# A change to a kernel

A Trainium2 kernel in Tile. Each change is traced through the code before it is run; then its result is given, and at the end why.

## The reference

~~~python
import numpy as np
import jax
import jax.numpy as jnp
def _softmax(x, axis=-1):
    return jax.nn.softmax(x, axis=axis)
def _gelu(x):
    return jax.nn.gelu(x, approximate=True)
def _silu(x):
    return jax.nn.silu(x)
def _sigmoid(x):
    return jax.nn.sigmoid(x)
def _layernorm(x, axis=-1, eps=1e-05):
    m = jnp.mean(x, axis=axis, keepdims=True)
    v = jnp.var(x, axis=axis, keepdims=True)
    return (x - m) / jnp.sqrt(v + eps)
def _scatter_add(tgt, idx, src, axis=0):
    return tgt.at[idx].add(src)
def _segment_sum(src, seg, n):
    return jax.ops.segment_sum(src, seg, n)
kernel_name = 'mk_adaln_ffn_d1_seqx_r4_e85548'
def setup_inputs(seed: int=0):
    np.random.seed(seed)
    _w = jnp.asarray
    def _rec_inputs():
        import jax
        import jax.numpy as jnp
        _rk = jax.random.key(seed)
        x = 7.971e-05 + 1 * jax.random.normal(jax.random.fold_in(_rk, 1), (16, 256, 256), jnp.float32)
        _lenS = 256 - jax.random.randint(jax.random.fold_in(_rk, 7), (16,), 0, max(1, 256 // 4) + 1, jnp.int32)
        _lenS2 = 256 - jax.random.randint(jax.random.fold_in(_rk, 8), (16,), 0, max(1, 256 // 4) + 1, jnp.int32)
        itok_B_0_6 = jax.random.randint(jax.random.fold_in(_rk, 11), (16,), 0, 7, jnp.int32)
        return (x, itok_B_0_6)
    x, itok_B_0_6 = _rec_inputs()
    def _L0_cond_setup():
        import jax, jax.numpy as jnp
        import numpy as np
        N_PROFILES = 8
        HIDDEN = 256
        BOTTLENECK = 128
        EPS = 1e-05
        key = jax.random.key(seed)
        ks = jax.random.split(key, 8)
        B, S, H, K, P = (16, 512, HIDDEN, BOTTLENECK, N_PROFILES)
        down_w = jax.random.normal(ks[0], (P, H, K), dtype=jnp.float32) * (1.0 / np.sqrt(H))
        down_b = jax.random.normal(ks[1], (P, K), dtype=jnp.float32) * 0.01
        up_w = jax.random.normal(ks[2], (P, K, H), dtype=jnp.float32) * (1.0 / np.sqrt(K))
        up_b = jax.random.normal(ks[3], (P, H), dtype=jnp.float32) * 0.01
        ln_g = jnp.ones((P, H), dtype=jnp.float32)
        ln_b = jnp.zeros((P, H), dtype=jnp.float32)
        hidden = jax.random.normal(ks[4], (B, S, H), dtype=jnp.float32)
        profile_ids = jax.random.randint(ks[5], (B,), 0, P)
        return {'hidden': hidden, 'profile_ids': profile_ids, 'down_w': down_w, 'down_b': down_b, 'up_w': up_w, 'up_b': up_b, 'ln_g': ln_g, 'ln_b': ln_b}
    _L0_cond_all = _L0_cond_setup()
    _L0_cond_in = {k: v for k, v in _L0_cond_all.items() if k in ('down_w', 'down_b', 'up_w', 'up_b', 'ln_g', 'ln_b')}
    del _L0_cond_all
    def _L0_ffn_setup():
        import jax, jax.numpy as jnp
        import numpy as np
        TOP_K = 2
        def _mlp(x, w1, b1, w2, b2):
            h = jax.nn.gelu(jnp.einsum('bsd,di->bsi', x, w1) + b1)
            return jnp.einsum('bsi,id->bsd', h, w2) + b2
        key = jax.random.key(seed)
        ks = jax.random.split(key, 8)
        B, S, D, I, E = (2, 512, 256, 1024, 8)
        s_in = 1.0 / np.sqrt(D)
        s_mid = 1.0 / np.sqrt(I)
        return {'x': jax.random.normal(ks[0], (B, S, D), jnp.float32), 'gate_w': jax.random.normal(ks[1], (D, E), jnp.float32) * s_in, 'gate_b': jnp.zeros((E,), jnp.float32), 'sh_w1': jax.random.normal(ks[2], (D, I), jnp.float32) * s_in, 'sh_b1': jnp.zeros((I,), jnp.float32), 'sh_w2': jax.random.normal(ks[3], (I, D), jnp.float32) * s_mid, 'sh_b2': jnp.zeros((D,), jnp.float32), 'ew1': jax.random.normal(ks[4], (E, D, I), jnp.float32) * s_in, 'eb1': jnp.zeros((E, I), jnp.float32), 'ew2': jax.random.normal(ks[5], (E, I, D), jnp.float32) * s_mid, 'eb2': jnp.zeros((E, D), jnp.float32)}
    _L0_ffn_all = _L0_ffn_setup()
    _L0_ffn_in = {k: v for k, v in _L0_ffn_all.items() if k in ('gate_w', 'gate_b', 'sh_w1', 'sh_b1', 'sh_w2', 'sh_b2', 'ew1', 'eb1', 'ew2', 'eb2')}
    del _L0_ffn_all
    return {'x': x, 'itok_B_0_6': itok_B_0_6, 'L0_cond_down_w': _L0_cond_in['down_w'], 'L0_cond_down_b': _L0_cond_in['down_b'], 'L0_cond_up_w': _L0_cond_in['up_w'], 'L0_cond_up_b': _L0_cond_in['up_b'], 'L0_cond_ln_g': _L0_cond_in['ln_g'], 'L0_cond_ln_b': _L0_cond_in['ln_b'], 'L0_ffn_gate_w': _L0_ffn_in['gate_w'], 'L0_ffn_gate_b': _L0_ffn_in['gate_b'], 'L0_ffn_sh_w1': _L0_ffn_in['sh_w1'], 'L0_ffn_sh_b1': _L0_ffn_in['sh_b1'], 'L0_ffn_sh_w2': _L0_ffn_in['sh_w2'], 'L0_ffn_sh_b2': _L0_ffn_in['sh_b2'], 'L0_ffn_ew1': _L0_ffn_in['ew1'], 'L0_ffn_eb1': _L0_ffn_in['eb1'], 'L0_ffn_ew2': _L0_ffn_in['ew2'], 'L0_ffn_eb2': _L0_ffn_in['eb2']}
def reference(x, itok_B_0_6, L0_cond_down_w, L0_cond_down_b, L0_cond_up_w, L0_cond_up_b, L0_cond_ln_g, L0_cond_ln_b, L0_ffn_gate_w, L0_ffn_gate_b, L0_ffn_sh_w1, L0_ffn_sh_b1, L0_ffn_sh_w2, L0_ffn_sh_b2, L0_ffn_ew1, L0_ffn_eb1, L0_ffn_ew2, L0_ffn_eb2):
    import jax
    import jax.numpy as jnp
    def _L0_cond_ref(hidden, profile_ids, down_w, down_b, up_w, up_b, ln_g, ln_b):
        import jax, jax.numpy as jnp
        import numpy as np
        N_PROFILES = 8
        HIDDEN = 256
        BOTTLENECK = 128
        EPS = 1e-05
        Wd = down_w[profile_ids]
        bd = down_b[profile_ids][:, None]
        Wu = up_w[profile_ids]
        bu = up_b[profile_ids][:, None]
        g = ln_g[profile_ids][:, None]
        b = ln_b[profile_ids][:, None]
        z = jax.nn.relu(jnp.einsum('bsh,bhk->bsk', hidden, Wd) + bd)
        y = hidden + jnp.einsum('bsk,bkh->bsh', z, Wu) + bu
        mu = jnp.mean(y, axis=-1, keepdims=True)
        var = jnp.mean(jnp.square(y - mu), axis=-1, keepdims=True)
        return (y - mu) * jax.lax.rsqrt(var + EPS) * g + b
    def _L0_ffn_ref(x, gate_w, gate_b, sh_w1, sh_b1, sh_w2, sh_b2, ew1, eb1, ew2, eb2):
        import jax, jax.numpy as jnp
        import numpy as np
        TOP_K = 2
        def _mlp(x, w1, b1, w2, b2):
            h = jax.nn.gelu(jnp.einsum('bsd,di->bsi', x, w1) + b1)
            return jnp.einsum('bsi,id->bsd', h, w2) + b2
        E = ew1.shape[0]
        router_probs = jax.nn.softmax(jnp.einsum('bsd,de->bse', x, gate_w) + gate_b, axis=-1)
        expert_values, expert_indices = jax.lax.top_k(router_probs, k=TOP_K)
        expert_values = expert_values / (jnp.sum(expert_values, axis=-1, keepdims=True) + 1e-09)
        h = jax.nn.gelu(jnp.einsum('bsd,edi->bsei', x, ew1) + eb1)
        all_outputs = jnp.einsum('bsei,eid->bsed', h, ew2) + eb2
        one_hot = jax.nn.one_hot(expert_indices, E, dtype=x.dtype)
        weights_E = (one_hot * expert_values[..., None]).sum(axis=2)
        moe_out = jnp.einsum('bse,bsed->bsd', weights_E, all_outputs)
        return x + _mlp(x, sh_w1, sh_b1, sh_w2, sh_b2) + moe_out
    x = x + _L0_ffn_ref(_L0_cond_ref(x, itok_B_0_6, L0_cond_down_w, L0_cond_down_b, L0_cond_up_w, L0_cond_up_b, L0_cond_ln_g, L0_cond_ln_b), L0_ffn_gate_w, L0_ffn_gate_b, L0_ffn_sh_w1, L0_ffn_sh_b1, L0_ffn_sh_w2, L0_ffn_sh_b2, L0_ffn_ew1, L0_ffn_eb1, L0_ffn_ew2, L0_ffn_eb2)
    return x
_drawn_inputs = setup_inputs
def setup_inputs(seed=0):
    import zlib
    import numpy as np
    out = dict(_drawn_inputs(seed))
    spreads = {'L0_cond_ln_g': (1.0, 0.2),
     'L0_cond_ln_b': (0.0, 0.1),
     'L0_ffn_gate_b': (0.0, 0.1),
     'L0_ffn_sh_b1': (0.0, 0.1),
     'L0_ffn_sh_b2': (0.0, 0.1),
     'L0_ffn_eb1': (0.0, 0.339),
     'L0_ffn_eb2': (0.0, 0.1)}
    factors = {'L0_cond_down_b': 3.595, 'L0_cond_up_b': 3.505}
    for name, (base, spread) in spreads.items():
        noise = np.random.default_rng([zlib.crc32(name.encode()), seed]).standard_normal(out[name].shape)
        drawn = base * np.exp(spread * noise) if base else spread * noise
        out[name] = jnp.asarray(drawn.astype(out[name].dtype))
    for name, factor in factors.items():
        out[name] = (out[name] * factor).astype(out[name].dtype)
    return out
~~~

## The kernel

This version passes the check below. Parts that the changes do not touch are left out, as marked.

~~~python
from contextlib import ExitStack, nullcontext
import concourse.bass as bass
import concourse.tile as tile
from concourse import mybir
from concourse.bass import ds
from concourse.masks import make_identity
from concourse._compat import with_exitstack
F32 = mybir.dt.float32
F16 = mybir.dt.float16
BF16 = mybir.dt.bfloat16
I32 = mybir.dt.int32
AF = mybir.ActivationFunctionType
ALU = mybir.AluOpType
AX = mybir.AxisListType
PSUM = bass.MemoryType.PSUM
DRAM = bass.MemoryType.DRAM
P = 128
NB = 16
S = 256
D = 256
FF = 1024
E = 8
NT = NB * S
NTILE = NT // P
NC = FF // P
KC = D // P
BLK = 256
NFULL = 24
NPER = NFULL // 3
NHALF = 13
SURE = 5
POS_F = 2 * E
POS_H = POS_F + 2 * NFULL
NPOS = POS_H + NHALF
NV = E * NT + (NPOS - POS_F) * P
NBUF = 3
GRPS = (4, 4, 4, 4, 4, 4, 4, 4)
G0 = tuple(sum(GRPS[:g]) for g in range(len(GRPS) + 1))
TG = 1024
P0_AT = 5
RATIO = 1.3
N_ACT = 8
N_TAB = 3
TINY = 75
N_AHEAD = 16
ALT = (3, 5, 7)
SCAT = 2
HALF_AT = (3, 7, 11, 15, 19)
O_W1 = 0
O_W2 = 2 * KC * FF
WCOLS = O_W2 + 2 * NC * D
TAILF = 11 + D
EXP_MASK = 0x7F800000
S_BITS = float((127 + 14 + 127) << 23)
R_BITS = float(14 << 23)
ROOT_S_BITS = float(204 << 23)
ROOT_R_BITS = float(50 << 23)
LN_EPS = 1e-5
RSQRT_SEED = float(0x5F3759DF)
@with_exitstack
def adapter_moe_kernel(
    ctx: ExitStack,
    tc: tile.TileContext,
    x: bass.AP,
    xT: bass.AP,
    ids: bass.AP,
    adp: bass.AP,
    rows: bass.AP,
    lngb: bass.AP,
    gate_w: bass.AP,
    gate_b: bass.AP,
    ew: bass.AP,
    eb2: bass.AP,
    sb2: bass.AP,
    out: bass.AP,
):
    nc = tc.nc
    keep = ctx.enter_context(tc.tile_pool(name="keep", bufs=1))
    hp = ctx.enter_context(tc.tile_pool(name="hp", bufs=2))
    dp = ctx.enter_context(tc.tile_pool(name="dp", bufs=1, space=DRAM))
    ps_a = ctx.enter_context(tc.tile_pool(name="ps_a", bufs=3, space=PSUM))
    ps_y = ctx.enter_context(tc.tile_pool(name="ps_y", bufs=2, space=PSUM))
    ps_t = ctx.enter_context(tc.tile_pool(name="ps_t", bufs=3, space=PSUM))
    scr = dp.tile([E, P, WCOLS], F16, tag="scr", name="scr")
    scrt = dp.tile([E, P, TAILF], F32, tag="scrt", name="scrt")
    xrow = dp.tile([NT, 2 * D], F16, tag="xrow", name="xrow")
    idx = dp.tile([NV, 1], I32, tag="idx", name="idx")
    yrow = dp.tile([2 * NT + NV, D], F32, tag="yrow", name="yrow")
    def const(shape, dt, name):
        return keep.tile(shape, dt, tag=name, name=name)
    base = const([P, NTILE, D], F32, "base")
    xlnT = const([P, NB, 2, KC, S], F16, "xlnT")
    wsh = const([P, WCOLS], F16, "wsh")
    tsh = const([P, 11], F32, "tsh")
    L = const([P, NTILE, E], F32, "L")
    oh = const([P, 2, NTILE, E], F32, "oh")
    m1 = const([P, NTILE], F32, "m1")
    sli = const([P, 2, NTILE], I32, "sli")
    tst = [const([P, TAILF], F32, f"tst{i}") for i in range(NBUF)]
    ident = const([P, P], F16, "ident")
    make_identity(nc, ident)
    def pow2_scales(m, s_bits, r_bits):
        n = m.shape[1]
        e = hp.tile([P, n], I32, tag=f"p2e{n}", name=f"p2e{n}")
        nc.vector.tensor_scalar(m, m, 1e-18, None, ALU.max)
        nc.vector.tensor_scalar(e, m.bitcast(I32), EXP_MASK, None, ALU.bitwise_and)
        nc.vector.tensor_scalar(s_bits.bitcast(I32), e, -1.0, S_BITS, ALU.mult, ALU.add)
        nc.vector.tensor_scalar(r_bits.bitcast(I32), e, R_BITS, None, ALU.subtract)
    def pow2_root_scales(v, s_bits, r_bits):
        n = v.shape[1]
        e = hp.tile([P, n], I32, tag=f"p2e{n}", name=f"p2e{n}")
        nc.vector.tensor_scalar(v, v, 1e-36, None, ALU.max)
        nc.vector.tensor_scalar(
            e, v.bitcast(I32), 24, 23, ALU.logical_shift_right, ALU.logical_shift_left
        )
        nc.vector.tensor_scalar(s_bits.bitcast(I32), e, -1.0, ROOT_S_BITS, ALU.mult, ALU.add)
        nc.vector.tensor_scalar(r_bits.bitcast(I32), e, ROOT_R_BITS, None, ALU.add)
    def allmax(dst, src):
        nc.gpsimd.partition_all_reduce(dst, src, P, bass.bass_isa.ReduceOp.max)
    ids_sb = const([1, NB], I32, "ids_sb")
    gw32 = const([P, KC, E], F32, "gw32")
    gb_t = const([P, 32], F32, "gb_t")
# ... lines 123 to 150 left out
    def anchor(ins):
        pooled[:] = [getattr(ins, "ins", ins)]
    def rsqrt(pool, r, var, n):
        V = nc.vector
        t = pool.tile([P, n], F32, tag=f"rs_t{n}", name="rs_t")
        a = pool.tile([P, n], F32, tag=f"rs_a{n}", name="rs_a")
# ... lines 157 to 162 left out
        for _ in range(3):
# ... lines 164 to 172 left out
    def halves(w):
        return w[:, O_W1 : O_W1 + 2 * KC * FF], w[:, O_W2 : O_W2 + 2 * NC * D]
    def mlp_steps(xin, w, tail, evac, nt=2, act_hi=False, hh=None):
        n_tok = nt * P
        if hh is None:
            hh = hp.tile([P, 2, NC, BLK], F16, tag="hh", name="hh")
# ... lines 179 to 181 left out
        def g1(c):
            if c % 4 == 0:
                st["h"] = hp.tile([P, 4, BLK], F32, tag="h32", name="h32")
            h32 = st["h"]
            pa = ps_a.tile([P, BLK], F32, tag="pa", name="pa")
# ... lines 187 to 202 left out
            if c % 4 == 3:
                hi = hh[:, 0, c - 3 : c + 1, 0:n_tok]
                h4 = h32[:, :, 0:n_tok]
                if act_hi:
                    nc.scalar.activation(hi, h4, AF.Copy, scale=tail[:, 9:10])
                else:
                    nc.vector.tensor_scalar(hi, h4, tail[:, 9:10], None, ALU.mult)
                later.append(
                    lambda: nc.vector.scalar_tensor_tensor(
                        hh[:, 1, c - 3 : c + 1, 0:n_tok], h4, tail[:, 9:10], hi,
# ... lines 213 to 215 left out
        def g2(c):
            if c == 0:
                st["py"] = ps_y.tile([P, 2, D], F32, tag="py", name="py")
            py = st["py"]
            t = c // 4
            seq = [
                (hl, wl, k)
                for k in range((c % 4) * 2, (c % 4) * 2 + 2)
                for hl, wl in ((0, 0), (0, 1), (1, 0))
            ]
            for i, (hl, wl, k) in enumerate(seq):
                mm = nc.tensor.matmul(
                    py[:, t, :],
                    hh[:, hl, k, t * P : (t + 1) * P],
                    w2[:, wl, k, :],
                    start=c % 4 == 0 and i == 0,
                    stop=c % 4 == 3 and i == len(seq) - 1,
                )
                last_mm[:] = [getattr(mm, "ins", mm)]
            if c == 4 * nt - 1:
                later.append(lambda: evac(py))
        return g1, g2, nt
    pend = []
    last_mm = []
    later = []
    def settle(n):
        for f in later[:n]:
            f()
        del later[:n]
    def unit_steps(unit):
        g1, g2, nt = unit
        prev, pn = pend.pop() if pend else (None, 0)
        pend.append((g2, nt))
        for c in range(NC):
            n = len(later)
            g1(c)
            settle(n)
            yield
            if pn == 2 or (pn == 1 and c % 2):
                n = len(later)
                prev(c if pn == 2 else c // 2)
                settle(n)
                if c == NC - 1:
                    settle(9)
                yield
    def run_unit(unit):
        for _ in unit_steps(unit):
            pass
    def flush():
        g2, nt = pend.pop()
        settle(9)
        for c in range(4 * nt):
            g2(c)
        settle(9)
    def shared_unit(b, act_hi=False):
        def evac(py):
            dst = base[:, 2 * b : 2 * b + 2, :]
            nc.vector.scalar_tensor_tensor(dst, py, tsh[:, 10:11], dst, ALU.mult, ALU.add)
        return mlp_steps(xlnT[:, b], halves(wsh), tsh, evac, act_hi=act_hi)
    wst = []
    scaled = []
    evacuated = []
    junk = [xlnT[:, NB - 2 : NB].rearrange("p b l k s -> p (b l k s)")]
    def alloc_wst(pool):
        i = len(wst)
        wst.append(pool.tile([P, WCOLS], F16, tag=f"wst{i}", name=f"wst{i}", bufs=1))
    def prep_half(e, h):
        n = 2056 - 8 * h
        if e in ALT:
            o = 2 * 1024 + h * 2 * 2056
            t = xlnT.rearrange("p b l k s -> p (b l k s)")[:, o : o + 2 * n].bitcast(F32)
        else:
            t = wp.tile([P, 2056], F32, tag="wf", name="wf", bufs=2)
        nc.sync.dma_start(t[:, 0:n], ew[e, :, h * 2056 : h * 2056 + n])
        return t
    def prep_load(e):
        return [prep_half(e, h) for h in range(2)]
    class Prep:
        def __init__(self, e, wf):
            self.e, self.wf = e, wf
            self.m0 = wp.tile([P, 3], F32, tag="m0", name="m0")
            self.m = wp.tile([P, 3], F32, tag="m", name="m")
            self.sc = wp.tile([P, 3], F32, tag="sc", name="sc")
            self.rc = wp.tile([P, 3], F32, tag="rc", name="rc")
            self.tl = wp.tile([P, 11], F32, tag="tl", name="tl")
        def square(self, h):
            o = 2 * h
            nc.scalar.activation(
                junk[0], self.wf[h][:, 0:2048], AF.Square, accum_out=self.m0[:, o : o + 1]
            )
        def bmax(self):
            nc.vector.tensor_reduce(
                self.m0[:, 1:2], self.wf[0][:, 2048:2056], AX.X, ALU.max,
                apply_absolute_value=True,
            )
        def reduce(self, lo, hi):
            allmax(self.m[:, lo:hi], self.m0[:, lo:hi])
        def hscale(self):
            m = self.m
            nc.vector.scalar_tensor_tensor(
                m[:, 1:2], m[:, 1:2], 2.0, m[:, 1:2], ALU.mult, ALU.mult
            )
            nc.vector.scalar_tensor_tensor(
                m[:, 1:2], m[:, 0:1], hbound, m[:, 1:2], ALU.mult, ALU.add
            )
        def scales(self, lo, hi):
            pow2_root_scales(self.m[:, lo:hi], self.sc[:, lo:hi], self.rc[:, lo:hi])
        def tail1(self, tl):
            nc.vector.tensor_copy(tl[:, 0:8], self.wf[0][:, 2048:2056])
            nc.vector.tensor_tensor(tl[:, 8:9], rx[:, 0:1], self.rc[:, 0:1], ALU.mult)
            nc.vector.tensor_copy(tl[:, 9:10], self.sc[:, 1:2])
        def tail2(self, tl):
            rc = self.rc
            ins = nc.vector.tensor_tensor(tl[:, 10:11], rc[:, 1:2], rc[:, 2:3], ALU.mult)
            return getattr(ins, "ins", ins)
        def scale_steps(self):
            self.square(0)
            yield
            self.square(1)
            yield
            self.bmax()
            self.reduce(0, 3)
            yield
            self.hscale()
            self.scales(0, 3)
            self.tail1(self.tl)
            scaled[:] = [self.tail2(self.tl)]
            yield
        def weights(self):
            return wsh if self.e == E else wst[self.e % NBUF]
        def hi(self, h):
            w, o = self.weights(), (O_W1, O_W2)[h]
            ins = nc.scalar.activation(
                w[:, o : o + 2048], self.wf[h][:, 0:2048], AF.Copy,
                scale=self.sc[:, 2 * h : 2 * h + 1],
            )
            return getattr(ins, "ins", ins)
        def lo(self, h):
            w, o = self.weights(), (O_W1, O_W2)[h]
            ins = nc.vector.scalar_tensor_tensor(
                w[:, o + 2048 : o + 4096], self.wf[h][:, 0:2048],
                self.sc[:, 2 * h : 2 * h + 1], w[:, o : o + 2048], ALU.mult, ALU.subtract,
            )
            return getattr(ins, "ins", ins)
        def split_steps(self):
            e, tail = self.e, tst[self.e % NBUF]
            nc.vector.tensor_copy(tail[:, 0:11], self.tl)
            nc.sync.dma_start(tail[:, 11 : 11 + D], eb2[e : e + 1, :].partition_broadcast(P))
            for h in range(2):
                self.hi(h)
                yield
                self.lo(h)
                yield
        def steps(self):
            yield from self.scale_steps()
            yield from self.split_steps()
    def run(steps):
        for _ in steps:
            pass
    def store_split(e):
        for o in (O_W1, O_W2):
            nc.sync.dma_start(scr[e, :, o : o + 4096], wst[e % NBUF][:, o : o + 4096])
        nc.sync.dma_start(scrt[e], tst[e % NBUF])
    def adapter_load(ap, b, early=None):
        xt = ap.tile([P, 2, D], F32, tag="xt", name="xt", bufs=6)
        nc.sync.dma_start(xt, x[b * S : (b + 1) * S, :].rearrange("(t p) d -> p t d", p=P))
        xTt = ap.tile([P, KC, S], F32, tag="xTt", name="xTt", bufs=4)
        nc.sync.dma_start(xTt, xT[b])
        if early is not None:
            early()
        pid = nc.sync.value_load(ids_sb[0:1, b : b + 1], min_val=0, max_val=7)
        wa = ap.tile([P, 513], F32, tag="wa", name="wa", bufs=4)
        nc.sync.dma_start(wa, adp[ds(pid, 1)].rearrange("o p f -> (o p) f"))
        rw = ap.tile([P, 3, D], F32, tag="rw", name="rw", bufs=6)
        nc.sync.dma_start(
            rw.rearrange("p r d -> p (r d)"), rows[ds(pid, 1), :].partition_broadcast(P)
        )
        return xt, xTt, wa, rw
    def adapter_x(ap, loaded):
        y, xTt, wa, rw = loaded
        anchor(nc.gpsimd.tensor_tensor(y, y, rw[:, 0:1, :].broadcast_to([P, 2, D]), ALU.add))
        return y, xTt, wa, rw
    def adapter_z(ap, loaded):
        y, xTt, wa, rw = loaded
        pz = ps_t.tile([P, S], F32, tag="pt", name="pz")
        for k in range(KC):
            nc.tensor.matmul(
                pz, wa[:, k * P : (k + 1) * P], xTt[:, k, :], start=k == 0, stop=k == KC - 1
            )
        zT = ap.tile([P, S], F32, tag="zT", name="zT")
        return zT, lambda: nc.scalar.activation(zT, pz, AF.Relu, bias=wa[:, 512:513])
    def adapter_up(loaded, zT):
        wa = loaded[2]
        py = ps_t.tile([P, 2, D], F32, tag="pt", name="pya")
        for t in range(2):
            nc.tensor.matmul(
                py[:, t, :], zT[:, t * P : (t + 1) * P], wa[:, 256:512], start=True, stop=True
            )
        return py
    def adapter_stats(ap, loads, pys):
        n = len(loads)
        st = ap.tile([P, 2 * n, 6], F32, tag=f"st{n}", name="st")
        mv = ap.tile([P, 2 * n, 2], F32, tag=f"mv{n}", name="mv")
        rstd = ap.tile([P, 2 * n], F32, tag=f"rstd{n}", name="rstd")
# ... lines 420 to 426 left out
        for j in range(2 * n):
            nc.vector.bn_aggr(mv[:, j, :], st[:, j, :])
            yield
        yield from rsqrt(ap, rstd, mv[:, :, 1], 2 * n)
        for i in range(n):
            y, xTt, wa, rw = loads[i]
# ... lines 433 to 446 left out
    def adapter_hi(ap, b):
        hl = ap.tile([P, 2, 2, D], F16, tag="hl", name="hl")
        xn = base[:, 2 * b : 2 * b + 2, :]
        nc.scalar.activation(hl[:, :, 0, :], xn, AF.Copy, scale=sx[:, 0:1])
        return hl
    def adapter_lo(b, hl):
        xn = base[:, 2 * b : 2 * b + 2, :]
        ins = nc.vector.scalar_tensor_tensor(
            hl[:, :, 1, :], xn, sx[:, 0:1], hl[:, :, 0, :], ALU.mult, ALU.subtract
        )
        nc.sync.dma_start(
            xrow[b * S : (b + 1) * S, :].rearrange("(t p) f -> p t f", p=P),
            hl.rearrange("p t l d -> p t (l d)"),
        )
        return getattr(ins, "ins", ins)
    def adapter_T(b, hl):
        pt = ps_t.tile([P, 2, KC, S], F16, tag="pt", name="ptx")
        for t in range(2):
            for l in range(2):
                for k in range(KC):
                    nc.tensor.transpose(
                        pt[:, l, k, t * P : (t + 1) * P],
                        hl[:, t, l, k * P : (k + 1) * P],
                        ident,
                    )
        return lambda: nc.scalar.activation(xlnT[:, b], pt, AF.Copy)
    def gate(b):
        pg = ps_t.tile([P, 2, E], F32, tag="pt", name="pg")
        for t in range(2):
            tok = slice(t * P, (t + 1) * P)
            seq = [(xl, wl, k) for k in range(KC) for xl, wl in ((0, 0), (0, 1), (1, 0))]
            for i, (xl, wl, k) in enumerate(seq):
                nc.tensor.matmul(
                    pg[:, t, :], xlnT[:, b, xl, k, tok], gw[:, wl, k, :],
                    start=i == 0, stop=i == len(seq) - 1,
                )
# ... lines 483 to 486 left out
    def iota_f(n, name, base=0, step=1, cm=0, dt=F32):
        ti = const([P, n], I32, name + "_i")
        nc.gpsimd.iota(ti, pattern=[[step, n]], base=base, channel_multiplier=cm)
        if dt is I32:
            return ti
        tf = const([P, n], dt, name)
        nc.vector.tensor_copy(tf, ti)
        return tf
    rev8 = iota_f(E, "rev8", base=E, step=-1)
    vbase = iota_f(E, "vbase", step=NT)
    iota128 = iota_f(P, "iota128", dt=F16)
    iota_p = iota_f(1, "iota_p", cm=1)
# ... lines 499 to 505 left out
    def route_top(rp, g):
        V = nc.vector
        j0, GRP = G0[g], GRPS[g]
        TJ = [P, GRP, E]
        js = slice(j0, j0 + GRP)
        rev_b = rev8.unsqueeze(1).broadcast_to(TJ)
        def rt(shape, dt, name):
            return rp.tile(shape, dt, tag=name, name=name)
# ... lines 514 to 526 left out
        Lg = L[:, js, :]
        yield from first_max(Lg, m1[:, js], oh[:, 0, js, :])
        L2 = rt(TJ, F32, "L2")
        V.scalar_tensor_tensor(L2, oh[:, 0, js, :], -3.0e38, Lg, ALU.mult, ALU.add)
        yield
        m2 = rt([P, GRP], F32, "m2")
        yield from first_max(L2, m2, oh[:, 1, js, :])
        M = rt(TJ, F16, "M")
        V.tensor_tensor(M, oh[:, 0, js, :], oh[:, 1, js, :], ALU.add)
# ... lines 536 to 542 left out
    def route(rp, g):
        for v in route_top(rp, g):
            if v is not None:
                M = v
            yield None
        yield from route_slots(rp, g, M)
    routed = []
    def route_slots(rp, g, M):
        V = nc.vector
        j0, GRP = G0[g], GRPS[g]
        TJ = [P, GRP, E]
        js = slice(j0, j0 + GRP)
        def rt(shape, dt, name):
            return rp.tile(shape, dt, tag=name, name=name)
        pr = ps_t.tile(TJ, F32, tag="pt", name="pr")
# ... lines 558 to 583 left out
    def scatter_ids(n):
        for _ in range(min(n, len(todo))):
            c, j = todo.pop(0)
            with tc.issue_after(pooled[0]):
                ins = nc.gpsimd.indirect_dma_start(
                    out=idx[:, :],
                    out_offset=bass.IndirectOffsetOnAxis(ap=sli[:, c, j : j + 1], axis=0),
                    in_=tokid[:, c * NTILE + j : c * NTILE + j + 1],
                    in_offset=None,
                )
            apart("isc", ins)
    def apart(group, ins):
        ins = getattr(ins, "ins", ins)
        tc.declare_no_dep(ins, group=group, reason="rows of the scatters differ")
        tc.add_to_no_dep_group(group, ins)
# ... lines 599 to 603 left out
    NTH = NT // P
    PAD = E * NTH
# ... lines 606 to 625 left out
    def block_table(rp, ahead):
        V = nc.vector
        def rt(shape, dt, name):
            return rp.tile(shape, dt, tag=name, name=name)
        pc = ps_t.tile([P, E], F32, tag="pt", name="pc")
        mm = nc.tensor.matmul(pc, ones, mc[:, len(GRPS), :], start=True, stop=True)
        counted.append(getattr(mm, "ins", mm))
        nh = rt([P, E], I32, "nh")
        V.tensor_scalar(nh, pc, float(P - 1), None, ALU.add)
# ... lines 635 to 678 left out
        pi = ps_t.tile([P, P], F32, tag="pt", name="pi")
        pr = ps_t.tile([1, P], F32, tag="pt", name="prow")
# ... lines 681 to 683 left out
        V.tensor_copy(itab, pi[:, 0:NPOS])
        V.tensor_scalar(gtab, itab, NT - 1, None, ALU.bitwise_and)
        ei = rt([1, P], I32, "ei")
        V.tensor_copy(ei, pr)
# ... lines 688 to 705 left out
    def top2_weights(rp):
        V = nc.vector
        T8 = [P, NTILE, E]
        def rt(shape, name):
            return rp.tile(shape, F32, tag=name, name=name, bufs=1)
        tmp = rt(T8, "tmp")
        ex = rt(T8, "ex")
        V.tensor_tensor(tmp, L, m1.unsqueeze(2).broadcast_to(T8), ALU.subtract)
        nc.scalar.activation(ex, tmp, AF.Exp)
        rs = rt([P, NTILE], "rs")
        V.tensor_reduce(rs, ex, AX.X, ALU.add)
        V.reciprocal(rs, rs)
        pv = rt([P, 2, NTILE], "pv")
        for c in range(2):
            V.tensor_tensor(tmp, ex, oh[:, c], ALU.mult)
            V.tensor_reduce(pv[:, c, :], tmp, AX.X, ALU.add)
            V.tensor_tensor(pv[:, c, :], pv[:, c, :], rs, ALU.mult)
        den = rt([P, NTILE], "den")
        V.tensor_tensor(den, pv[:, 0, :], pv[:, 1, :], ALU.add)
        V.tensor_scalar(den, den, 1e-9, None, ALU.add)
        V.reciprocal(den, den)
        V.tensor_tensor(w1t, pv[:, 0, :], den, ALU.mult)
        V.tensor_tensor(w2t, pv[:, 1, :], den, ALU.mult)
    alloc_wst(keep)
    wp = ctx.enter_context(tc.tile_pool(name="wp", bufs=2))
    rp = ctx.enter_context(tc.tile_pool(name="rp", bufs=1))
    with tc.tile_pool(name="ap", bufs=2) as ap:
        fill = xlnT[:, NB - 3].rearrange("p l k s -> p (l k s)").bitcast(I32)[:, 0 : NV // P]
        nc.gpsimd.iota(fill, pattern=[[1, NV // P]], base=2 * NT, channel_multiplier=NV // P)
        def shared_steps():
            for b in range(NB):
                for _ in unit_steps(shared_unit(b, act_hi=b < N_ACT)):
                    yield False
                yield True
        fillers = shared_steps()
        clock = {"pe": 0.0, "dve": 0.0, "tiny": 75}
        delayed = []
        def at(k, f):
            delayed.append([k, f])
            return delayed[-1]
        def force(d):
            if d in delayed:
                delayed.remove(d)
                d[1]()
        def substep():
            next(fillers)
            clock["pe"] += 650
            clock["dve"] += 190
            scatter_ids(SCAT)
            for d in list(delayed):
                d[0] -= 1
                if d[0] <= 0:
                    delayed.remove(d)
                    d[1]()
        def dve(ns):
            clock["dve"] += ns
            while clock["pe"] < clock["dve"] * RATIO:
                substep()
        def pe(ns, k=0):
            clock["pe"] += ns
            for _ in range(k):
                substep()
        def merge(*gens):
            res = [[] for _ in gens]
            live = list(range(len(gens)))
            while live:
                for g in list(live):
                    v = next(gens[g], "end")
                    if v == "end":
                        live.remove(g)
                    elif v is None or isinstance(v, int):
                        dve(v or clock["tiny"])
                    else:
                        res[g].append(v)
            return res
        def chain(*gens):
            for g in gens:
                yield from g
        def call(f, ns=75):
            f()
            yield ns
        def whole_unit():
            while not next(fillers, True):
                pass
        ET = mybir.EngineType
        ALLE = {ET.SP, ET.PE, ET.DVE, ET.Activation}
        ld, hl, ys = {}, {}, {}
        with tc.manual_schedule(engines=ALLE | {ET.Pool}):
            nc.scalar.activation(warm, half, AF.Gelu_apprx_tanh)
            nc.sync.dma_start(ids_sb, ids)
            def first():
                nc.sync.dma_start(gb_t, lngb)
                nc.sync.dma_start(gw32, gate_w)
            ld[0] = adapter_load(ap, 0, first)
            wf = [prep_half(E, 0)]
            ld[1] = adapter_load(ap, 1)
            wf.append(prep_half(E, 1))
            nc.sync.dma_start(gateb_b, gate_b.partition_broadcast(P))
            nc.sync.dma_start(idx.rearrange("(p c) o -> p (c o)", p=P), fill)
            ld[2] = adapter_load(ap, 2)
            ld[3] = adapter_load(ap, 3)
            x_scales()
            def up(b):
                z, f = adapter_z(ap, ld[b])
                f()
                return adapter_up(ld[b], z)
            def now(gen):
                return [v for v in gen if not (v is None or isinstance(v, int))]
            adapter_x(ap, ld[0])
            py = up(0)
            ps = Prep(E, wf)
            ps.square(0)
            (ys[0],) = now(adapter_stats(ap, [ld[0]], [py]))
            ps.bmax()
            ps.reduce(0, 2)
            py = up(1)
            now(adapter_ln(0, ys.pop(0)))
            hl[0] = adapter_hi(ap, 0)
# ... lines 824 to 846 left out
        with tc.manual_schedule(engines={ET.SP}):
            NP = NB // 2
            lev, pys, preps = [], [], None
            def rest(n):
                for _ in range(n):
                    yield 0
            def ups(bs, n):
                yield from rest(n)
                zs = []
                for b in bs:
                    z, f = adapter_z(ap, ld[b])
                    pe(1708)
                    zs.append((b, z, at(2, f)))
                    yield 0
                yield from rest(3)
                for b, z, d in zs:
                    force(d)
                    pys.append(adapter_up(ld[b], z))
                    pe(1708)
                    yield 0
            def norm(bs, n):
                yield from rest(n)
                for i, b in enumerate(bs):
                    for j, ns in enumerate(adapter_ln(b, ys[b])):
                        yield ns
                        if i and j == 1:
                            hl[bs[0]] = adapter_hi(ap, bs[0])
                adapter_lo(bs[0], hl[bs[0]])
                yield 663
                hl[bs[1]] = adapter_hi(ap, bs[1])
                yield from rest(3)
                adapter_lo(bs[1], hl[bs[1]])
                yield 663
            def prep_calls():
                for _ in range(3):
                    yield from rest(4)
                    next(preps, None)
                    yield 0
            def step(p):
                nonlocal lev, pys, preps
                if p >= NP:
                    clock["tiny"] = TINY
                if p + 1 < NP:
                    for b in (2 * p + 2, 2 * p + 3):
                        ld[b] = adapter_load(ap, b)
                        adapter_x(ap, ld[b])
                if p == P0_AT:
                    preps = Prep(0, prep_load(0)).steps()
                if p == 1:
                    at(1, adapter_T(1, hl[1]))
                    pe(856, 1)
                for f in lev:
                    f()
                lev = []
                segs = []
                if p < NP:
                    segs.append(None)
                if 4 * (p - 1) in G0[1:] and p - 2 < NP:
                    g = G0.index(4 * (p - 1)) - 1
                    segs.append(route(rp, g))
                if 1 < p and p - 1 < NP:
                    segs.append(norm((2 * p - 2, 2 * p - 1), 7 if p < NP else 0))
                if p + 1 < NP:
                    segs.append(ups((2 * p + 2, 2 * p + 3), 9))
                if preps is not None:
                    segs.append(prep_calls())
                old = pys
                pys = []
                if p < NP:
                    segs[0] = adapter_stats(ap, [ld[2 * p], ld[2 * p + 1]], old)
                res = merge(*segs)
                if p < NP:
                    ys[2 * p], ys[2 * p + 1] = res[0]
                if p - 1 < NP:
                    ds_ = []
                    if p > 1:
                        for b in (2 * p - 2, 2 * p - 1):
                            ds_.append(at(1, adapter_T(b, hl[b])))
                            pe(856, 1)
                    pe(0, 1)
                    for d in ds_:
                        force(d)
                    for b in (2 * p - 2, 2 * p - 1):
                        lev.append(gate(b))
                        pe(300)
                if preps is not None:
                    next(preps, None)
            with tc.issue_after(started), tc.issue_after(pooled[0]), tc.issue_after(hi1):
                merge(ups((2, 3), 0))
                for p in range(1, 4):
                    step(p)
            for p in range(4, NP + 3):
                step(p)
            while delayed:
                substep()
            if preps is not None:
                run(preps)
            scatter_ids(99)
            nc.sync.dma_start(sb2_b, sb2.partition_broadcast(P))
    junk[0] = xlnT[:, 0:2].rearrange("p b l k s -> p (b l k s)")
    cp = ctx.enter_context(tc.tile_pool(name="cp", bufs=3))
    alloc_wst(cp)
    alloc_wst(cp)
    def ahead():
        for _ in range(N_AHEAD):
            next(fillers)
    with tc.manual_schedule(engines={ET.SP}):
        wf = prep_load(1)
        with tc.issue_after(routed[0]):
            run(Prep(1, wf).steps())
        store_split(0)
        block_table(rp, ahead)
        nxt = Prep(2, prep_load(2))
        store_split(1)
        run(nxt.steps())
        store_split(2)
    with tc.issue_after(counted[0]):
        for _ in range(N_TAB):
            whole_unit()
    last_gather = []
    units = []
    def full_unit(d):
        i = NPER * (d % 3) + d // 3
        return dict(nt=2, pos=POS_F + 2 * i, ring=(E + d) % NBUF, meta=i)
    for s in range(E):
        units.append(dict(nt=2, pos=2 * s, ring=s % NBUF, meta=None))
    for d in range(NFULL):
        units.append(full_unit(d))
        if d in HALF_AT:
            j = HALF_AT.index(d)
            units.append(dict(nt=1, pos=POS_H + j, ring=None, meta=j))
    NU = len(units)
    at_h = [s for s, u in enumerate(units) if u["nt"] == 1]
    HLOAD = {
        max(E - 1, (at_h[i - 1] if i else 0) + 2): units[h] for i, h in enumerate(at_h)
    }
    def block_gather(u):
        nt = u["nt"]
        xg = cp.tile([P, 2, 2 * D], F16, tag="xg", name="xg", bufs=4)
        for t in range(nt):
# ... lines 987 to 995 left out
    def block_weights(u):
        j = u["meta"]
        kw = {}
        if u["nt"] == 2:
            e = nc.sync.value_load(metaf[0:1, 0, j : j + 1], min_val=0, max_val=E - 1)
            chg = nc.sync.value_load(metaf[0:1, 1, j : j + 1], min_val=0, max_val=1)
            kw = dict(cond=chg, cond_hint=False)
            u["w"], u["tail"] = halves(wst[u["ring"]]), tst[u["ring"]]
        else:
            e = nc.sync.value_load(metah[0:1, j : j + 1], min_val=0, max_val=E - 1)
            u["w"] = [
                wp.tile([P, 2056], F32, tag="wf", name="wf", bufs=2)[:, 0:2048].bitcast(F16)
                for _ in range(2)
            ]
            u["tail"] = cp.tile([P, TAILF], F32, tag="tsth", name="tsth", bufs=1)
        src = scr[ds(e, 1)].rearrange("o p f -> (o p) f")
        nc.sync.dma_start(u["tail"], scrt[ds(e, 1)].rearrange("o p f -> (o p) f"), **kw)
        for w, lo in zip(u["w"], (O_W1, O_W2)):
            nc.sync.dma_start(w, src[:, lo : lo + 4096], **kw)
    def block_T(u):
        nt, xg = u["nt"], u["xg"]
        pt = ps_t.tile([P, 2, KC, BLK], F16, tag="pt", name="ptg")
# ... lines 1018 to 1024 left out
        xgT = cp.tile([P, 2, KC, BLK], F16, tag="xgT", name="xgT", bufs=2)
# ... lines 1026 to 1028 left out
    def block_unit(u, hh=None):
        nt, tail, static = u["nt"], u["tail"], u["meta"] is None
        def evac(py):
            ysb = cp.tile([P, 2, D], F32, tag="ysb", name="ysb", bufs=2)
            with tc.issue_after(scaled[0]) if static else nullcontext():
                ins = nc.vector.scalar_tensor_tensor(
                    ysb[:, 0:nt], py[:, 0:nt], tail[:, 10:11],
                    tail[:, 11 : 11 + D].unsqueeze(1).broadcast_to([P, nt, D]),
                    ALU.mult, ALU.add,
                )
            evacuated[:] = [getattr(ins, "ins", ins)]
            for t in range(nt):
                q = u["pos"] + t
                ins = nc.gpsimd.indirect_dma_start(
                    out=yrow[:, :],
                    out_offset=bass.IndirectOffsetOnAxis(ap=itab[:, q : q + 1], axis=0),
                    in_=ysb[:, t, :],
                    in_offset=None,
                )
                apart("ysc", ins)
        return mlp_steps(u["xgT"], u["w"], tail, evac, nt, hh=hh)
    def extra_half(j):
        u = dict(nt=1, pos=POS_H + j, ring=None, meta=j)
        block_gather(u)
        block_weights(u)
        block_T(u)
        hh = cp.tile([P, 2, NC, P], F16, tag="hhx", name="hhx", bufs=1)
        g1, g2, _ = block_unit(u, hh)
        for c in range(NC):
            g1(c)
            settle(9)
        for c in range(4):
            g2(c)
        settle(9)
    def combine_load(g):
        yl = wst[g % NBUF].bitcast(F32).rearrange("p (c j d) -> p c j d", c=2, d=D)
        for c in range(2):
            r0 = c * NT + g * TG
            nc.sync.dma_start(
                yl[:, c], yrow[r0 : r0 + TG, :].rearrange("(j p) d -> p j d", p=P)
            )
        return yl
    def combine(b, yl):
        for t in range(2):
            j = 2 * b + t
            for c, w in ((0, w1t), (1, w2t)):
                nc.vector.scalar_tensor_tensor(
                    base[:, j, :], yl[:, c, j % (TG // P), :], w[:, j : j + 1], base[:, j, :],
                    ALU.mult, ALU.add,
                )
        nc.sync.dma_start(
            out[b * S : (b + 1) * S, :].rearrange("(t p) d -> p t d", p=P),
            base[:, 2 * b : 2 * b + 2, :],
        )
    def add_x(b):
        xr = xlnT[:, 2 + b % 2].rearrange("p l k s -> p (l k s)").bitcast(F32)
        xr = xr.rearrange("p (t d) -> p t d", t=2)
        nc.sync.dma_start(xr, x[b * S : (b + 1) * S, :].rearrange("(t p) d -> p t d", p=P))
        bb = base[:, 2 * b : 2 * b + 2, :]
        nc.gpsimd.tensor_tensor(bb, bb, xr, ALU.add)
        nc.gpsimd.tensor_tensor(bb, bb, sb2_b.unsqueeze(1).broadcast_to([P, 2, D]), ALU.add)
    with tc.manual_schedule(engines={ET.SP}):
        for u in units[:3]:
            block_gather(u)
        nxt = Prep(3, prep_load(3))
        run(nxt.scale_steps())
        for u in units[:E]:
            u["w"], u["tail"] = halves(wst[u["ring"]]), tst[u["ring"]]
        block_T(units[0])
        for s, u in enumerate(units):
            if s + 3 < NU:
                block_gather(units[s + 3])
            for n, _ in enumerate(unit_steps(block_unit(u))):
                if n == 6 and s + 1 < NU:
                    block_T(units[s + 1])
            e = s + 2
            if 2 < e < E:
                if e + 1 < E:
                    wf = prep_load(e + 1)
                run(nxt.split_steps())
                store_split(e)
                if e + 1 < E:
                    nxt = Prep(e + 1, wf)
                    run(nxt.scale_steps())
            elif E <= e < NU:
                if units[e]["nt"] == 2:
                    block_weights(units[e])
            if s in HLOAD:
                block_weights(HLOAD[s])
            if s == 12:
                with tc.issue_after(evacuated[0]):
                    top2_weights(cp)
            if s > 12 and s - 13 < NB:
                with tc.issue_after(last_gather[0]):
                    add_x(s - 13)
        settle(9)
        count = nc.values_load(used[0:1, 0:1], min_val=0, max_val=2 * NFULL + NHALF)
        with tc.If(count > 2 * NFULL + SURE):
            for j in range(SURE, SURE + 2):
                extra_half(j)
            with tc.If(count > 2 * NFULL + SURE + 2):
                for j in range(SURE + 2, NHALF):
                    extra_half(j)
        if True:
            for _ in fillers:
                pass
            flush()
            yl = {g: combine_load(g) for g in range(NBUF)}
            for b in range(NB):
                g = b * S // TG
                if b * S % TG == 0 and g not in yl:
                    yl[g] = combine_load(g)
                combine(b, yl[g])
def _layout(i):
    import numpy as np
    a = {k: np.asarray(v) for k, v in i.items()}
    x = a["x"]
    pre, ffn = "L0_cond_", "L0_ffn_"
    wd = a[pre + "down_w"].reshape(8, KC, P, P).transpose(0, 2, 1, 3).reshape(8, P, KC * P)
    adp = np.concatenate([wd, a[pre + "up_w"], a[pre + "down_b"][:, :, None]], axis=2)
    rows = np.concatenate([a[pre + "up_b"], a[pre + "ln_g"], a[pre + "ln_b"]], axis=1)
    lngb = np.concatenate(
        [a[pre + "ln_g"].reshape(P, 16), a[pre + "ln_b"].reshape(P, 16)], axis=1
    )
    w1 = np.concatenate([a[ffn + "ew1"], a[ffn + "sh_w1"][None]])
    w2 = np.concatenate([a[ffn + "ew2"], a[ffn + "sh_w2"][None]])
    b1 = np.concatenate([a[ffn + "eb1"], a[ffn + "sh_b1"][None]])
    n = E + 1
    ew = np.concatenate(
        [
            w1.reshape(n, KC, P, FF).transpose(0, 2, 1, 3).reshape(n, P, KC * FF),
            b1.reshape(n, NC, P).transpose(0, 2, 1),
            w2.reshape(n, NC, P, D).transpose(0, 2, 1, 3).reshape(n, P, NC * D),
        ],
        axis=2,
    )
    return {
        "x": x.reshape(NT, D),
        "xT": x.reshape(NB, S, KC, P).transpose(0, 3, 2, 1),
        "ids": a["itok_B_0_6"].reshape(1, NB),
        "adp": adp,
        "rows": rows,
        "lngb": lngb,
        "gate_w": a[ffn + "gate_w"].reshape(KC, P, E).transpose(1, 0, 2),
        "gate_b": a[ffn + "gate_b"].reshape(1, E),
        "ew": ew,
        "eb2": a[ffn + "eb2"],
        "sb2": a[ffn + "sh_b2"].reshape(1, D),
    }
def kernel(**inputs):
    import numpy as _np
    import concourse.bacc as _bacc
    import concourse.tile as _tile
    from concourse import mybir as _mybir
    from concourse.bass_utils import run_bass_kernel_spmd as _run
    nc = _bacc.Bacc("TRN2", target_bir_lowering=False, num_devices=1)
    arrays, args = {}, []
    for name, a in _layout(inputs).items():
        a = _np.ascontiguousarray(a)
        arrays[f"in_{name}_dram"] = a
        args.append(
            nc.dram_tensor(
# ... lines 1191 to 1193 left out
    args.append(nc.dram_tensor("out_0_dram", (NT, D), F32, kind="ExternalOutput").ap())
    with _tile.TileContext(nc) as tc:
        adapter_moe_kernel(tc, *args)
    r = _run(nc, [arrays], core_ids=[0])
    return r.results[0]["out_0_dram"].reshape(NB, S, D)
~~~

## The check

Each version is built for the chip and then run in the instruction-level simulator with its race detector on. The run must end, and the outputs must be finite and agree with the reference within bounds. A version can fail by a data race, a semaphore race, a deadlock, NaN or inf, wrong values, a read of memory that it has not written, or a refusal by the build. The simulator fills memory that was never written with NaN and refuses most reads of bytes that still belong to an earlier tile. Tile gives a tile its slot at its first write; tiles of one tag take their slots in the order in which the code first writes them, while other ready work may be reordered; a deadlock over slots is found when the kernel is built.

## Change 1, to the kernel above

~~~diff
--- before.py
+++ after.py
@@ -45,6 +45,9 @@
 N_AHEAD = 16
 ALT = (3, 5, 7)
 SCAT = 2
+MID = (4, 6)
+ACT_T = 16
+LASTC = 1
 HALF_AT = (3, 7, 11, 15, 19)
 O_W1 = 0
 O_W2 = 2 * KC * FF
@@ -734,7 +737,7 @@
         nc.gpsimd.iota(fill, pattern=[[1, NV // P]], base=2 * NT, channel_multiplier=NV // P)
         def shared_steps():
             for b in range(NB):
-                for _ in unit_steps(shared_unit(b, act_hi=b < N_ACT)):
+                for _ in unit_steps(shared_unit(b, act_hi=b < N_ACT or b >= ACT_T)):
                     yield False
                 yield True
         fillers = shared_steps()
@@ -1061,7 +1064,11 @@
             g2(c)
         settle(9)
     def combine_load(g):
-        yl = wst[g % NBUF].bitcast(F32).rearrange("p (c j d) -> p c j d", c=2, d=D)
+        if g < NBUF:
+            yl = wst[g]
+        else:
+            yl = xlnT[:, 2:10].rearrange("p b l k s -> p (b l k s)")
+        yl = yl.bitcast(F32).rearrange("p (c j d) -> p c j d", c=2, d=D)
         for c in range(2):
             r0 = c * NT + g * TG
             nc.sync.dma_start(
@@ -1076,6 +1083,7 @@
                     base[:, j, :], yl[:, c, j % (TG // P), :], w[:, j : j + 1], base[:, j, :],
                     ALU.mult, ALU.add,
                 )
+    def store(b):
         nc.sync.dma_start(
             out[b * S : (b + 1) * S, :].rearrange("(t p) d -> p t d", p=P),
             base[:, 2 * b : 2 * b + 2, :],
@@ -1115,6 +1123,8 @@
                     block_weights(units[e])
             if s in HLOAD:
                 block_weights(HLOAD[s])
+            if s in MID:
+                whole_unit()
             if s == 12:
                 with tc.issue_after(evacuated[0]):
                     top2_weights(cp)
@@ -1130,15 +1140,17 @@
                 for j in range(SURE + 2, NHALF):
                     extra_half(j)
         if True:
+            yl = {g: combine_load(g) for g in range(NT // TG)}
             for _ in fillers:
                 pass
+            for b in range(NB - 1):
+                combine(b, yl[b * S // TG])
+                if b < NB - LASTC:
+                    store(b)
+            combine(NB - 1, yl[NT // TG - 1])
             flush()
-            yl = {g: combine_load(g) for g in range(NBUF)}
-            for b in range(NB):
-                g = b * S // TG
-                if b * S % TG == 0 and g not in yl:
-                    yl[g] = combine_load(g)
-                combine(b, yl[g])
+            for b in range(NB - LASTC, NB):
+                store(b)
 def _layout(i):
     import numpy as np
     a = {k: np.asarray(v) for k, v in i.items()}
~~~

### Trace

1. The diff, in order.
   - Constants: `MID = (4, 6)`, `ACT_T = 16`, `LASTC = 1`.
   - `shared_steps`: `act_hi=b < N_ACT or b >= ACT_T`.
   - `combine_load`: g = 0..2 use `wst[g]`. Otherwise it uses `xlnT[:, 2:10]`, viewed as F32 [P, 2, 8, 256].
   - `combine`: the output DMA moves into a new `store(b)`.
   - Unit loop: `whole_unit()` runs at s = 4 and s = 6.
   - Ending: all four `combine_load` calls come first, then the fillers, combines 0..14 with stores, combine 15, `flush()`, and store 15.

2. `act_hi`: b runs 0..15, so `b >= 16` is never true. Each unit keeps the path it had, and this hunk does nothing.

3. Shapes in `combine_load`. `wst` holds WCOLS = 2·2·1024 + 2·8·256 = 8192 F16, which is 4096 F32 = 2·8·256. `xlnT` is [P, 16, 2, 2, 256] with 1024 elements per b, so blocks 2..9 also give 8192 F16. NT // TG = 4, so g is 0..3 and only g = 3 takes the `xlnT` view. The last rows are r0 = 4096 + 3072 = 7168 up to 8192 = 2·NT, inside `yrow`. The shapes are legal.

4. Does the g = 3 load overwrite `xlnT` blocks that a remaining shared unit still reads? `add_x` already overwrites blocks 2 and 3, and `prep_half` for e = 3 writes from element 2048 up to 2048 + 4112 + 4096 = 10256, reaching into block 10. That load precedes the unit loop in the code. The passing version therefore needs units 2..10 to have read `xlnT` by then, so the remaining fillers can only read blocks from 11 up. Other later users of 2..9 are the preps of 3, 5 and 7 (split by s = 5) and `add_x` (s = 13..28). All are traced before the load, so it is ordered after them. This place closes.

5. `whole_unit()` at s = 4 and 6. `while not next(fillers, True)` stops at the unit's `True`, or at once if the generator is exhausted. The shared unit pops the pending g2 of block unit 4, runs it between its own g1 steps, and leaves its own g2 pending. Block unit 5 then pops that one.
   - The call at s = 4 comes after `run(nxt.split_steps())` with e = 6, which writes `wst[0]` and `tst[0]`. Unit 4 has ring 4 % 3 = 1, so its pending g2 reads `wst[1]`.
   - `wst[1]` is next written at s = 5 (e = 7, ring 1), after the g2 of unit 4 has been traced. At s = 6, `block_weights(units[8])` writes ring 8 % 3 = 2 before `whole_unit()`. The pending unit 6 has ring 0. No collision.

6. PSUM and the tile queues for those extra units. Each takes one `py` and eight `pa` tiles in the same order as any other unit, and each `py` is released by its evacuation in `later`. The interleaving is the ordinary one, so no slot cycle appears.

7. The ending: what is pending when the four loads are traced? The units are 8 static, 24 full and 5 half, so NU = 37. `HALF_AT` ends at 19, so the last unit is `full_unit(23)`: i = 8·2 + 7 = 23, ring = 31 % 3 = 1, pos = 16 + 46 = 62.
   - `unit_steps` does `prev, pn = pend.pop()` and then `pend.append((g2, nt))`. During s = 36 it runs the g2 of unit 35 and leaves the g2 of unit 36 pending.
   - The following `settle(9)` only empties `later`. The evacuation of unit 36 is not there yet, because `later.append(lambda: evac(py))` happens inside its g2 at c = 4·nt − 1 = 7.
   - `extra_half` calls its own g1 and g2 and never touches `pend`.

8. Does anything run that g2 before the loads? The next line is `yl = {g: combine_load(g) for g in range(NT // TG)}`. Only afterwards does `for _ in fillers` start a unit that pops `pend`. If no filler remains, `flush()` does it, later still. In both cases all eight load DMAs are traced before the last block's second matmul and its scatter. The old ending ran the fillers and `flush()` before any load.

9. First consequence, weights. `combine_load(1)` writes all of `wst[1]`. The g2 of unit 36 then reads `w2[:, wl, k, :]` from `halves(wst[1])`. Tile follows traced order, so the matmul waits for the DMA and reads FP32 result bytes as F16. A low half-word of an FP32 value holds mantissa bits, and about one pattern in 32 has the F16 exponent all ones, which is inf or NaN. With 128 partitions and 4096 F16 elements read per partition, such patterns are certain in practice.

10. Second consequence, `yrow`. The scatters of unit 36 write `yrow[:, :]` at `itab[:, 62]` and `itab[:, 63]`, after the loads in traced order, so they wait for the loads. Rows 0..8191 are written only by these scatters. If block 23 holds real assignments, its rows have never been written when `combine_load` reads them, and the simulator's memory there holds NaN. `combine` multiplies by `w1t` or `w2t` and adds into `base`.

11. Is block 23 real? `block_table` is partly left out, so its table entries cannot be traced. By count, 8192 assignments minus 8·256 in static units leave about 6144, or 48 blocks of 128 before padding, against 24 full slots of two. The last full slot is thus likely in use. If it were padding, the matmul of step 9 would still read inf or NaN.

12. Could this be a race instead? The `apart("ysc", ins)` group relaxes only scatter against scatter. The loads are not in the group, so loads and the later scatter are ordered, though in the wrong sense. The matmul after the `wst[1]` DMA is ordered too. The accesses are ordered and the data is wrong.

13. Combines before `flush`. With a filler left, unit 15 runs the g2 of unit 14 and `settle(9)` at c = 7, so `base` for b ≤ 14 is complete before its stores. Only b = 15 waits in `pend`. `combine(15)` and the later evacuation both add into the same `base` rows in traced order, and `store(15)` follows `flush()`. This part is sound.

14. Weighing. The riskiest change is the placement of the loads, and no line closes it. On every schedule the last full block's output is missed by the combine loads and its second weight matrix is overwritten by `combine_load(1)`. The never-written rows show themselves as NaN fill, and the garbage F16 weights as inf or NaN. NaN is the expected first symptom. A report of the unwritten `yrow` read is the next most likely, then merely wrong values.

Verdict before the run: it produces NaN or inf (chance of passing: 4 in 100).

### Result

The version produced NaN or inf.

~~~text
NonfiniteError: yrow_76 has 12800 nan elements, 4.8828125%
~~~

## Trying a fix

Step 10 found this: the `yrow` loads precede unit 36's scatters. The percentage makes one load 262144 elements, 1024 rows of 256; 12800 NaN elements are 50 unwritten rows. The repair must trace that unit's second matmuls, evacuation and scatters before any load, even if no filler remains.

~~~diff
--- before.py
+++ after.py
@@ -1141,4 +1141,7 @@
                     extra_half(j)
         if True:
+            if next(fillers, None) is None:
+                flush()
+            whole_unit()
             yl = {g: combine_load(g) for g in range(NT // TG)}
             for _ in fillers:
@@ -1149,5 +1152,6 @@
                     store(b)
             combine(NB - 1, yl[NT // TG - 1])
-            flush()
+            if pend:
+                flush()
             for b in range(NB - LASTC, NB):
                 store(b)
~~~

A remaining shared unit runs unit 36's `g2` and, at `c == NC - 1`, its evacuation; otherwise `flush()` does. Every scatter and every read of `wst[1]` then precedes the loads. Combines still precede the final flush when unit 15 is pending, and `if pend` avoids popping an empty list. No new tile is added. The remaining risk is a fault that the NaN hid: the early shared units at `MID`, or the load into `xlnT[:, 2:10]`, whose earlier readers rest partly on left-out lines. Chance of passing: 88 in 100.

The patched version passed the check.

The run confirms that tracing unit 36's held `g2` before the loads cures the NaN; the patched version was not run on a chip. It does not show which branch of `if next(fillers, None) is None:` ran, so the `flush()` branch and `if pend:` are unproven. Placing the loads after `for _ in fillers` would also do while a filler is left.

## Why change 1 failed

The deciding rule comes from the code and from traced order: a consumer must be traced after the deferred work that produces its rows. The `settle(9)` before the loads cannot stand in for that, because `evac` enters `later` only inside the held `g2`. In the kernel before the change, the fillers and `flush()` stood before every load.

A chip would be harmed too, because those rows would be stale and `wst[1]` would be overwritten before its last use.

The trace in hindsight. Steps 7, 8 and 10 decided it, and they hold. The overwritten `wst[1]` of step 9 is a second fault by the code, which the message does not show. The patched version removes it with the same lines.

The result bears on the doubt of step 11: some rows of one load window were unwritten. The message names only `yrow_76`, but the patch moves no scatters ahead of the loads except those of unit 36, and with it the NaN is gone, so the pending block holds real assignments. Step 4 inferred the remaining fillers from the passing kernel. Step 13 assumed that a filler was left; the patch does not need that assumption for its loads.

To carry over. When loads are hoisted above the drain of a software pipeline, list the stage still held back at that point, with every buffer it has yet to write or read. If a filler call does the draining, check that a filler is left.
